# A change to a kernel

A Trainium2 kernel in raw Bass. Each change is traced through the code before it is run; then its result is given, and at the end why.

## The inputs

From the reference program:

~~~python
kernel_name = 'mk_rec_standalone_d1_rec_r8_14d24b'
~~~

The reference program's inputs, by name, type and shape:

~~~text
r_history_ids: int32 [512, 200]
r_history_mask: bool [512, 200]
r_target_ids: int32 [512]
L0_rec_emb: float32 [12500, 64]
L0_rec_W1a: float32 [256, 128]
L0_rec_b1a: float32 [128]
L0_rec_W2a: float32 [128, 1]
L0_rec_b2a: float32 [1]
L0_rec_W1p: float32 [256, 128]
L0_rec_b1p: float32 [128]
L0_rec_W2p: float32 [128, 1]
L0_rec_b2p: float32 [1]
~~~

## The kernel

This version passes the check below.

~~~python
from contextlib import ExitStack
import concourse.bass as bass
from concourse import mybir
F32 = mybir.dt.float32
I32 = mybir.dt.int32
U32 = mybir.dt.uint32
ALU = mybir.AluOpType
ACT = mybir.ActivationFunctionType
AX = mybir.AxisListType
P = 128
CHUNK = 8
HALF = 4
RING = 5
BLOCK = RING * CHUNK
NEG_MASK = -3e38
NEG_START = -1e37
def din_attention(nc, ids, mask, target, emb, w1a, b1a, w2a, b2a, w1p, b1p, w2p, b2p, out):
    B, T = ids.shape
    V, D = emb.shape
    H = w1a.shape[1]
    G = B // P
    N = T // BLOCK
    assert B == G * P and T == N * BLOCK and 2 * D == P and H == P
    with ExitStack() as ctx:
        def sb(name, shape, dt=F32):
            return ctx.enter_context(nc.sbuf_tensor(name, shape, dt))
        def psum(name, shape):
            return ctx.enter_context(nc.psum_tensor(name, shape, F32))
        def sem(name):
            return ctx.enter_context(nc.semaphore(name))
        raw_ids = sb("raw_ids", [P, G, T], I32)
        wrap = sb("wrap", [P, G * T])
        row_idx = sb("row_idx", [P, G * T + BLOCK], U32)
        raw_target = sb("raw_target", [P, G], I32)
        wrap_target = sb("wrap_target", [P, G])
        target_idx = sb("target_idx", [P, G], U32)
        mask_u8 = sb("mask_u8", [P, G, T], mybir.dt.uint8)
        neg_bias = sb("neg_bias", [P, G * T])
        ident = sb("ident", [P, P])
        w_feat = sb("w_feat", [P, H])
        w_diff = sb("w_diff", [D, H])
        w_target = sb("w_target", [D, H])
        wp_feat = sb("wp_feat", [P, H])
        wp_diff = sb("wp_diff", [D, H])
        wp_target = sb("wp_target", [D, H])
        w2a_sb = sb("w2a_sb", [H, 1])
        w2p_sb = sb("w2p_sb", [H, 1])
        b1a_sb = sb("b1a_sb", [H, 1])
        b1p_sb = sb("b1p_sb", [H, 1])
        b2a_sb = sb("b2a_sb", [P, 1])
        b2p_sb = sb("b2p_sb", [1, 1])
        t_rows = sb("t_rows", [P, G, D])
        t_cols = sb("t_cols", [D, G, P])
        c_row = sb("c_row", [H, G, P])
        idx = sb("idx", [P, BLOCK], U32)
        hist = sb("hist", [P, RING, CHUNK + 1, 2, D])
        neg_score = sb("neg_score", [P, RING, CHUNK + 1])
        prob = sb("prob", [P, RING, CHUNK + 1])
        count = sb("count", [P, RING, CHUNK + 1])
        prob_sum = sb("prob_sum", [P, CHUNK + 1])
        weighted = sb("weighted", [P, CHUNK + 1, D])
        feat = sb("feat", [P, 2, HALF, P])
        hidden = sb("hidden", [H, 2, HALF, P])
        relu = sb("relu", [H, 2, HALF, P])
        denom = sb("denom", [P, 1])
        inv = sb("inv", [P, 1])
        user = sb("user", [P, 2, D])
        user_feat = sb("user_feat", [P, P])
        user_relu = sb("user_relu", [H, P])
        logits = sb("logits", [1, B])
        ps_h = psum("ps_h", [P, 2, HALF, P])
        ps_hidden = psum("ps_hidden", [H, 2, HALF, P])
        ps_score = psum("ps_score", [P, 2, 512])
        ps_misc = psum("ps_misc", [P, 512])
        ps_pred = psum("ps_pred", [P, 512])
        ids_in, target_in, mask_in = sem("ids_in"), sem("target_in"), sem("mask_in")
        weights_in, out_stored = sem("weights_in"), sem("out_stored")
        zeroed, ident_ready = sem("zeroed"), sem("ident_ready")
        target_clamp, ids_clamp, mask_step = sem("target_clamp"), sem("ids_clamp"), sem("mask_step")
        target_idx_ready, targets_gathered = sem("target_idx_ready"), sem("targets_gathered")
        weights_folded, targets_transposed = sem("weights_folded"), sem("targets_transposed")
        t_cols_ready, c_row_product = sem("t_cols_ready"), sem("c_row_product")
        c_row_ready, constants_ready, state_reset = sem("c_row_ready"), sem("constants_ready"), sem("state_reset")
        idx_staged, chunk_begun = sem("idx_staged"), sem("chunk_begun")
        gathered = [sem(f"gathered{s}") for s in range(RING)]
        product_ready = sem("product_ready")
        h_transposed, feat_ready, hidden_product = sem("h_transposed"), sem("feat_ready"), sem("hidden_product")
        hidden_ready, relu_ready, scores_ready = sem("hidden_ready"), sem("relu_ready"), sem("scores_ready")
        neg_score_ready, max_ready, probs_ready = sem("neg_score_ready"), sem("max_ready"), sem("probs_ready")
        weighted_ready, sums_ready, denom_ready = sem("weighted_ready"), sem("sums_ready"), sem("denom_ready")
        user_ready, user_transposed, user_feat_ready = sem("user_ready"), sem("user_transposed"), sem("user_feat_ready")
        pred_product, pred_relu_ready, logit_product = sem("pred_product"), sem("pred_relu_ready"), sem("logit_product")
        logits_ready = sem("logits_ready")
        WEIGHT_LOADS = 14
        block = ctx.enter_context(nc.Block())
        @block.sync
        def _(sp):
            sp.dma_start(raw_target[:, :], target).then_inc(target_in, 16)
            sp.dma_start(raw_ids[:, :, :], ids.rearrange("(g p) t -> p g t", p=P)).then_inc(ids_in, 16)
            sp.dma_start(mask_u8[:, :, :], mask.rearrange("(g p) t -> p g t", p=P)).then_inc(mask_in, 16)
            for w1, feat_w, diff_w, target_w in ((w1a, w_feat, w_diff, w_target),
                                                 (w1p, wp_feat, wp_diff, wp_target)):
                sp.dma_start(feat_w[0:D, :], w1[0:D, :]).then_inc(weights_in, 16)
                sp.dma_start(target_w[:, :], w1[D:2 * D, :]).then_inc(weights_in, 16)
                sp.dma_start(diff_w[:, :], w1[2 * D:3 * D, :]).then_inc(weights_in, 16)
                sp.dma_start(feat_w[D:2 * D, :], w1[3 * D:4 * D, :]).then_inc(weights_in, 16)
            sp.dma_start(w2a_sb[:, :], w2a).then_inc(weights_in, 16)
            sp.dma_start(w2p_sb[:, :], w2p).then_inc(weights_in, 16)
            sp.dma_start(b1a_sb[:, :], b1a.rearrange("(h a) -> h a", a=1)).then_inc(weights_in, 16)
            sp.dma_start(b1p_sb[:, :], b1p.rearrange("(h a) -> h a", a=1)).then_inc(weights_in, 16)
            sp.dma_start(b2a_sb[:, :], b2a.rearrange("(h a) -> h a", a=1).broadcast_to([P, 1])).then_inc(weights_in, 16)
            sp.dma_start(b2p_sb[:, :], b2p.rearrange("(h a) -> h a", a=1)).then_inc(weights_in, 16)
            sp.wait_ge(logits_ready, G)
            sp.dma_start(out.rearrange("(a b) -> a b", a=1), logits[:, :]).then_inc(out_stored, 16)
            sp.wait_ge(out_stored, 16)
        @block.gpsimd
        def _(pool):
            nc.gpsimd.memset(ident[:, :], 0.0).then_inc(zeroed, 1)
            pool.wait_ge(zeroed, 1)
            nc.gpsimd.affine_select(out=ident[:, :], in_=ident[:, :], compare_op=ALU.not_equal, fill=1.0,
                                    base=0, pattern=[[-1, P]], channel_multiplier=1).then_inc(ident_ready, 1)
            pool.wait_ge(target_idx_ready, 1)
            for g in range(G):
                pool.indirect_dma_start(t_rows[:, g, :], None, emb,
                                        bass.IndirectOffsetOnAxis(target_idx[:, g:g + 1], 0)
                                        ).then_inc(targets_gathered, 16)
            with pool.Fori(0, G * N) as n:
                for s in range(RING):
                    pool.wait_ge(idx_staged, n * RING + (s + 1))
                    pool.sem_inc(chunk_begun)
                    for j in range(CHUNK):
                        col = s * CHUNK + j
                        pool.indirect_dma_start(hist[:, s, j, 0, :], None, emb,
                                                bass.IndirectOffsetOnAxis(idx[:, col:col + 1], 0)
                                                ).then_inc(gathered[s], 16)
        @block.tensor
        def _(pe):
            pe.wait_ge(ident_ready, 1)
            pe.wait_ge(targets_gathered, 16 * G)
            for g in range(G):
                last = nc.tensor.transpose(ps_misc[0:D, g * P:(g + 1) * P], t_rows[:, g, :], ident[:, :])
            last.then_inc(targets_transposed, 1)
            pe.wait_ge(weights_folded, 4)
            pe.wait_ge(t_cols_ready, 1)
            nc.tensor.matmul(ps_pred[:, :], w_target[:, :], t_cols[:, :, :].rearrange("d g p -> d (g p)"),
                             start=True, stop=True).then_inc(c_row_product, 1)
            pe.wait_ge(c_row_ready, 1)
            with pe.Fori(0, G) as g:
                with pe.Fori(0, N) as i:
                    n = g * N + i
                    first = n * (2 * RING)
                    for step in range(2 * RING + 2):
                        if 1 <= step <= 2 * RING:
                            half = (step - 1) % 2
                            pe.wait_ge(feat_ready, first + step)
                            if step >= 3:
                                pe.wait_ge(hidden_ready, first + (step - 2))
                            nc.tensor.matmul(ps_hidden[:, half, :, :].rearrange("h a b -> h (a b)"), w_feat[:, :],
                                             feat[:, half, :, :].rearrange("f a b -> f (a b)"),
                                             start=True, stop=True).then_inc(hidden_product, 1)
                        if step >= 2:
                            s, half = (step - 2) // 2, step % 2
                            pe.wait_ge(relu_ready, first + (step - 1))
                            if half == 0 and s >= 1:
                                pe.wait_ge(neg_score_ready, n * RING + s)
                            for j in range(HALF):
                                col = s * CHUNK + half * HALF + j
                                last = nc.tensor.matmul(ps_score[:, s % 2, col:col + 1], relu[:, half, j, :],
                                                        w2a_sb[:, :], start=True, stop=True)
                            last.then_inc(scores_ready, 1)
                        if step < 2 * RING:
                            s, half = step // 2, step % 2
                            if half == 0:
                                pe.wait_ge(gathered[s], (n + 1) * (16 * CHUNK))
                                pe.wait_ge(product_ready, n * RING + (s + 1))
                            if step >= 2:
                                pe.wait_ge(feat_ready, first + (step - 1))
                            for j in range(HALF):
                                last = nc.tensor.transpose(
                                    ps_h[:, half, j, :],
                                    hist[:, s, half * HALF + j, :, :].rearrange("p a d -> p (a d)"), ident[:, :])
                            last.then_inc(h_transposed, 1)
                pe.wait_ge(user_ready, (g + 1) * 2)
                nc.tensor.transpose(ps_misc[:, 0:P], user[:, :, :].rearrange("p a d -> p (a d)"), ident[:, :]
                                    ).then_inc(user_transposed, 1)
                nc.tensor.matmul(ps_pred[:, 0:P], wp_target[:, :],
                                 t_cols[:, bass.ds(g, 1), :].rearrange("d a p -> d (a p)"), start=True, stop=False)
                pe.wait_ge(user_feat_ready, g + 1)
                nc.tensor.matmul(ps_pred[:, 0:P], wp_feat[:, :], user_feat[:, :],
                                 start=False, stop=True).then_inc(pred_product, 1)
                pe.wait_ge(pred_relu_ready, g + 1)
                nc.tensor.matmul(ps_misc[0:1, P:2 * P], w2p_sb[:, :], user_relu[:, :],
                                 start=True, stop=True).then_inc(logit_product, 1)
        @block.scalar
        def _(act):
            act.wait_ge(c_row_product, 1)
            act.wait_ge(weights_in, 16 * WEIGHT_LOADS)
            nc.scalar.activation(c_row[:, :, :].rearrange("h g p -> h (g p)"), ps_pred[:, :], ACT.Identity,
                                 bias=b1a_sb[:, 0:1]).then_inc(c_row_ready, 1)
            with act.Fori(0, G) as g:
                with act.Fori(0, N) as i:
                    n = g * N + i
                    first = n * (2 * RING)
                    def relus(q):
                        act.wait_ge(hidden_ready, first + (q + 1))
                        if q >= 2:
                            act.wait_ge(scores_ready, first + (q - 1))
                        nc.scalar.activation(relu[:, q % 2, :, :], hidden[:, q % 2, :, :], ACT.Relu
                                             ).then_inc(relu_ready, 1)
                    def probs(s):
                        act.wait_ge(max_ready, n * RING + (s + 1))
                        nc.scalar.activation(prob[:, s, :], neg_score[:, s, :], ACT.Exp, scale=-1.0,
                                             bias=neg_score[:, (s + 1) % RING, CHUNK:CHUNK + 1]
                                             ).then_inc(probs_ready, 1)
                    def features(q):
                        act.wait_ge(h_transposed, first + (q + 1))
                        if q >= 2:
                            act.wait_ge(hidden_product, first + (q - 1))
                        nc.scalar.copy(feat[:, q % 2, :, :], ps_h[:, q % 2, :, :]).then_inc(feat_ready, 1)
                    for step in range(2 * RING + 2):
                        if 1 <= step <= 2 * RING:
                            relus(step - 1)
                        if step < 2 * RING:
                            features(step)
                        if step >= 3 and step % 2 == 1:
                            probs((step - 3) // 2)
                act.wait_ge(user_transposed, g + 1)
                nc.scalar.copy(user_feat[:, :], ps_misc[:, 0:P]).then_inc(user_feat_ready, 1)
                act.wait_ge(pred_product, g + 1)
                nc.scalar.activation(user_relu[:, :], ps_pred[:, 0:P], ACT.Relu,
                                     bias=b1p_sb[:, 0:1]).then_inc(pred_relu_ready, 1)
                act.wait_ge(logit_product, g + 1)
                nc.scalar.activation(logits[0:1, bass.ds(g * P, P)], ps_misc[0:1, P:2 * P], ACT.Identity,
                                     bias=b2p_sb[0:1, 0:1]).then_inc(logits_ready, 1)
        @block.vector
        def _(dve):
            def clamp(raw, wrapped, done, steps, before):
                nc.vector.tensor_scalar(wrapped, raw, 0, V, ALU.is_lt, ALU.mult).then_inc(steps, 1)
                dve.wait_ge(steps, before + 1)
                nc.vector.tensor_tensor(wrapped, wrapped, raw, ALU.add).then_inc(steps, 1)
                dve.wait_ge(steps, before + 2)
                return nc.vector.tensor_scalar(done, wrapped, 0, V - 1, ALU.max, ALU.min)
            dve.wait_ge(target_in, 16)
            clamp(raw_target[:, :], wrap_target[:, :], target_idx[:, :], target_clamp, 0
                  ).then_inc(target_idx_ready, 1)
            dve.wait_ge(ids_in, 16)
            flat_ids = raw_ids[:, :, :].rearrange("p g t -> p (g t)")
            clamp(flat_ids[:, 0:BLOCK], wrap[:, 0:BLOCK], row_idx[:, 0:BLOCK], ids_clamp, 0).then_inc(ids_clamp, 1)
            dve.wait_ge(ids_clamp, 3)
            nc.vector.tensor_copy(idx[:, :], row_idx[:, 0:BLOCK]).then_inc(idx_staged, RING)
            clamp(flat_ids[:, BLOCK:], wrap[:, BLOCK:], row_idx[:, BLOCK:G * T], ids_clamp, 3).then_inc(ids_clamp, 1)
            nc.vector.memset(row_idx[:, G * T:], 0).then_inc(ids_clamp, 1)
            dve.wait_ge(ids_clamp, 7)
            dve.wait_ge(weights_in, 16 * WEIGHT_LOADS)
            for feat_w, diff_w, target_w in ((w_feat, w_diff, w_target), (wp_feat, wp_diff, wp_target)):
                nc.vector.tensor_tensor(feat_w[0:D, :], feat_w[0:D, :], diff_w[:, :], ALU.add
                                        ).then_inc(weights_folded, 1)
                nc.vector.tensor_tensor(target_w[:, :], target_w[:, :], diff_w[:, :], ALU.subtract
                                        ).then_inc(weights_folded, 1)
            dve.wait_ge(mask_in, 16)
            nc.vector.tensor_scalar(neg_bias[:, :], mask_u8[:, :, :].rearrange("p g t -> p (g t)"),
                                    NEG_MASK, -NEG_MASK, ALU.mult, ALU.add).then_inc(mask_step, 1)
            dve.wait_ge(mask_step, 1)
            nc.vector.tensor_scalar(neg_bias[:, :], neg_bias[:, :], b2a_sb[:, 0:1], None, ALU.subtract
                                    ).then_inc(mask_step, 1)
            dve.wait_ge(mask_step, 2)
            nc.vector.memset(count[:, :, :], 1.0).then_inc(constants_ready, 1)
            dve.wait_ge(targets_transposed, 1)
            nc.vector.tensor_copy(t_cols[:, :, :].rearrange("d g p -> d (g p)"), ps_misc[0:D, :]
                                  ).then_inc(t_cols_ready, 1)
            dve.wait_ge(constants_ready, 1)
            dve.wait_ge(c_row_ready, 1)
            with dve.Fori(0, G) as g:
                nc.vector.memset(hist[:, 0, CHUNK, 0, :], 0.0).then_inc(state_reset, 1)
                nc.vector.memset(count[:, 0, CHUNK:CHUNK + 1], 0.0).then_inc(state_reset, 1)
                nc.vector.memset(neg_score[:, 0, CHUNK:CHUNK + 1], -NEG_START).then_inc(state_reset, 1)
                with dve.Fori(0, N) as i:
                    n = g * N + i
                    first = n * (2 * RING)
                    chunks = n * RING
                    def products(s):
                        dve.wait_ge(gathered[s], (n + 1) * (16 * CHUNK))
                        nc.vector.tensor_tensor(hist[:, s, 0:CHUNK, 1, :], hist[:, s, 0:CHUNK, 0, :],
                                                t_rows[:, bass.ds(g, 1), :].broadcast_to([P, CHUNK, D]),
                                                ALU.mult).then_inc(product_ready, 1)
                    def hidden_sum(q):
                        dve.wait_ge(hidden_product, first + (q + 1))
                        if q >= 2:
                            dve.wait_ge(relu_ready, first + (q - 1))
                        nc.vector.tensor_tensor(hidden[:, q % 2, :, :], ps_hidden[:, q % 2, :, :],
                                                c_row[:, bass.ds(g, 1), :].broadcast_to([H, HALF, P]), ALU.add).then_inc(hidden_ready, 1)
                    def maximum(s):
                        if s == 0:
                            dve.wait_ge(state_reset, (g + 1) * 3)
                        dve.wait_ge(scores_ready, first + (2 * s + 2))
                        nc.vector.scalar_tensor_tensor(
                            out=neg_score[:, s, 0:CHUNK], in0=ps_score[:, s % 2, s * CHUNK:(s + 1) * CHUNK],
                            scalar=-1.0, in1=neg_bias[:, bass.ds(n * BLOCK + s * CHUNK, CHUNK)],
                            op0=ALU.mult, op1=ALU.add).then_inc(neg_score_ready, 1)
                        dve.wait_ge(neg_score_ready, chunks + (s + 1))
                        nc.vector.tensor_reduce(neg_score[:, (s + 1) % RING, CHUNK:CHUNK + 1], neg_score[:, s, :],
                                                AX.X, ALU.min).then_inc(max_ready, 1)
                    def running_sums(s):
                        dve.wait_ge(probs_ready, chunks + (s + 1))
                        nc.vector.tensor_tensor(weighted[:, :, :], hist[:, s, :, 0, :],
                                                prob[:, s, :].unsqueeze(2).broadcast_to([P, CHUNK + 1, D]), ALU.mult
                                                ).then_inc(weighted_ready, 1)
                        nc.vector.tensor_tensor_reduce(
                            out=prob_sum[:, :], in0=prob[:, s, :], in1=count[:, s, :], scale=1.0, scalar=0.0,
                            op0=ALU.mult, op1=ALU.add,
                            accum_out=count[:, (s + 1) % RING, CHUNK:CHUNK + 1]).then_inc(sums_ready, 1)
                        dve.wait_ge(weighted_ready, chunks + (s + 1))
                        nc.vector.tensor_reduce(hist[:, (s + 1) % RING, CHUNK, 0, :],
                                                weighted[:, :, :].rearrange("p j d -> p d j"),
                                                AX.X, ALU.add).then_inc(sums_ready, 1)
                        nc.vector.tensor_copy(idx[:, s * CHUNK:(s + 1) * CHUNK],
                                              row_idx[:, bass.ds((n + 1) * BLOCK + s * CHUNK, CHUNK)]
                                              ).then_inc(idx_staged, 1)
                        dve.wait_ge(sums_ready, (chunks + (s + 1)) * 2)
                    for step in range(2 * RING + 2):
                        if step < 2 * RING and step % 2 == 0:
                            products(step // 2)
                        if 1 <= step <= 2 * RING:
                            hidden_sum(step - 1)
                        if step >= 3 and step % 2 == 1:
                            maximum((step - 3) // 2)
                            running_sums((step - 3) // 2)
                nc.vector.tensor_scalar(denom[:, :], count[:, 0, CHUNK:CHUNK + 1], 1e-8, None, ALU.max
                                        ).then_inc(denom_ready, 1)
                dve.wait_ge(denom_ready, g * 2 + 1)
                nc.vector.reciprocal(inv[:, :], denom[:, :]).then_inc(denom_ready, 1)
                dve.wait_ge(denom_ready, g * 2 + 2)
                nc.vector.tensor_scalar(user[:, 0, :], hist[:, 0, CHUNK, 0, :], inv[:, 0:1], None, ALU.mult
                                        ).then_inc(user_ready, 1)
                dve.wait_ge(user_ready, g * 2 + 1)
                nc.vector.tensor_tensor(user[:, 1, :], user[:, 0, :],
                                        t_rows[:, bass.ds(g, 1), :].rearrange("p a d -> p (a d)"), ALU.mult
                                        ).then_inc(user_ready, 1)
def kernel(**inputs):
    import numpy as np
    import concourse.bacc as bacc
    from concourse import mybir as mb
    from concourse.bass_utils import run_bass_kernel_spmd
    nc = bacc.Bacc("TRN2", target_bir_lowering=False, num_devices=1)
    order = ["r_history_ids", "r_history_mask", "r_target_ids", "L0_rec_emb", "L0_rec_W1a", "L0_rec_b1a",
             "L0_rec_W2a", "L0_rec_b2a", "L0_rec_W1p", "L0_rec_b1p", "L0_rec_W2p", "L0_rec_b2p"]
    arrays, args = {}, []
    for name in order:
        a = np.ascontiguousarray(inputs[name])
        if name == "r_target_ids":
            a = np.ascontiguousarray(a.reshape(-1, P).T)
        arrays[name] = a
        args.append(nc.dram_tensor(name, a.shape, mb.dt.from_np(a.dtype), kind="ExternalInput").ap())
    out = nc.dram_tensor("logits_out", (inputs["r_target_ids"].shape[0],), mb.dt.float32,
                         kind="ExternalOutput").ap()
    din_attention(nc, *args, out)
    r = run_bass_kernel_spmd(nc, [arrays], core_ids=[0])
    return r.results[0]["logits_out"]
~~~

## The check

Each version is built for the chip and then run in the instruction-level simulator with its race detector on. The run must end, and the outputs must be finite and agree with the reference within bounds. A version can fail by a data race, a semaphore race, a deadlock, NaN or inf, wrong values, a read of memory that it has not written, or a refusal by the build. The simulator fills memory that was never written with NaN and refuses most reads of bytes that still belong to an earlier tile. The race detector takes semaphore waits and drains, with what follows from them, as order. Queue order serves between TensorE's matmuls and transposes, except in the row-tile case below; on another engine it does not order a compute instruction's write after an earlier compute instruction's read, whatever the distance. It also counts as data races, when nothing orders them, two engines on one PSUM bank and 32-partition quadrant, reads included; two matmuls from different row tiles of one tiling mode into one bank and quadrant; and two Pool instructions in which different Q7 cores both read or both write the same 16 partitions, the cores being counted from each operand's start partition. A wait on an engine's compute instruction covers its earlier compute instructions. Most reads of SBUF or PSUM bytes last written under another tensor's name are refused, padding included.

## Change 1, to the kernel above

~~~diff
--- before.py
+++ after.py
@@ -43,15 +43,15 @@
         wp_feat = sb("wp_feat", [P, H])
         wp_diff = sb("wp_diff", [D, H])
         wp_target = sb("wp_target", [D, H])
-        w2a_sb = sb("w2a_sb", [H, 1])
+        w2a_row = sb("w2a_row", [P, H])
         w2p_sb = sb("w2p_sb", [H, 1])
-        b1a_sb = sb("b1a_sb", [H, 1])
+        b1a_row = sb("b1a_row", [P, H])
         b1p_sb = sb("b1p_sb", [H, 1])
         b2a_sb = sb("b2a_sb", [P, 1])
         b2p_sb = sb("b2p_sb", [1, 1])
         t_rows = sb("t_rows", [P, G, D])
         t_cols = sb("t_cols", [D, G, P])
-        c_row = sb("c_row", [H, G, P])
+        c_row = sb("c_row", [P, G, H])
         idx = sb("idx", [P, BLOCK], U32)
         hist = sb("hist", [P, RING, CHUNK + 1, 2, D])
         neg_score = sb("neg_score", [P, RING, CHUNK + 1])
@@ -60,8 +60,9 @@
         prob_sum = sb("prob_sum", [P, CHUNK + 1])
         weighted = sb("weighted", [P, CHUNK + 1, D])
         feat = sb("feat", [P, 2, HALF, P])
-        hidden = sb("hidden", [H, 2, HALF, P])
-        relu = sb("relu", [H, 2, HALF, P])
+        hidden = sb("hidden", [P, 2, HALF, H])
+        relu_w2 = sb("relu_w2", [P, CHUNK, H])
+        neg_dot = sb("neg_dot", [P, RING, CHUNK])
         denom = sb("denom", [P, 1])
         inv = sb("inv", [P, 1])
         user = sb("user", [P, 2, D])
@@ -69,8 +70,7 @@
         user_relu = sb("user_relu", [H, P])
         logits = sb("logits", [1, B])
         ps_h = psum("ps_h", [P, 2, HALF, P])
-        ps_hidden = psum("ps_hidden", [H, 2, HALF, P])
-        ps_score = psum("ps_score", [P, 2, 512])
+        ps_hidden = psum("ps_hidden", [P, 2, HALF, H])
         ps_misc = psum("ps_misc", [P, 512])
         ps_pred = psum("ps_pred", [P, 512])
         ids_in, target_in, mask_in = sem("ids_in"), sem("target_in"), sem("mask_in")
@@ -85,7 +85,7 @@
         gathered = [sem(f"gathered{s}") for s in range(RING)]
         product_ready = sem("product_ready")
         h_transposed, feat_ready, hidden_product = sem("h_transposed"), sem("feat_ready"), sem("hidden_product")
-        hidden_ready, relu_ready, scores_ready = sem("hidden_ready"), sem("relu_ready"), sem("scores_ready")
+        hidden_ready, dots_ready, w2a_negated = sem("hidden_ready"), sem("dots_ready"), sem("w2a_negated")
         neg_score_ready, max_ready, probs_ready = sem("neg_score_ready"), sem("max_ready"), sem("probs_ready")
         weighted_ready, sums_ready, denom_ready = sem("weighted_ready"), sem("sums_ready"), sem("denom_ready")
         user_ready, user_transposed, user_feat_ready = sem("user_ready"), sem("user_transposed"), sem("user_feat_ready")
@@ -104,9 +104,10 @@
                 sp.dma_start(target_w[:, :], w1[D:2 * D, :]).then_inc(weights_in, 16)
                 sp.dma_start(diff_w[:, :], w1[2 * D:3 * D, :]).then_inc(weights_in, 16)
                 sp.dma_start(feat_w[D:2 * D, :], w1[3 * D:4 * D, :]).then_inc(weights_in, 16)
-            sp.dma_start(w2a_sb[:, :], w2a).then_inc(weights_in, 16)
+            sp.dma_start(w2a_row[:, :], w2a.rearrange("h a -> a h").broadcast_to([P, H])).then_inc(weights_in, 16)
             sp.dma_start(w2p_sb[:, :], w2p).then_inc(weights_in, 16)
-            sp.dma_start(b1a_sb[:, :], b1a.rearrange("(h a) -> h a", a=1)).then_inc(weights_in, 16)
+            sp.dma_start(b1a_row[:, :], b1a.rearrange("(a h) -> a h", a=1).broadcast_to([P, H])
+                         ).then_inc(weights_in, 16)
             sp.dma_start(b1p_sb[:, :], b1p.rearrange("(h a) -> h a", a=1)).then_inc(weights_in, 16)
             sp.dma_start(b2a_sb[:, :], b2a.rearrange("(h a) -> h a", a=1).broadcast_to([P, 1])).then_inc(weights_in, 16)
             sp.dma_start(b2p_sb[:, :], b2p.rearrange("(h a) -> h a", a=1)).then_inc(weights_in, 16)
@@ -142,32 +143,25 @@
             last.then_inc(targets_transposed, 1)
             pe.wait_ge(weights_folded, 4)
             pe.wait_ge(t_cols_ready, 1)
-            nc.tensor.matmul(ps_pred[:, :], w_target[:, :], t_cols[:, :, :].rearrange("d g p -> d (g p)"),
-                             start=True, stop=True).then_inc(c_row_product, 1)
+            for g in range(G):
+                last = nc.tensor.matmul(ps_pred[:, g * H:(g + 1) * H], t_cols[:, g, :], w_target[:, :],
+                                        start=True, stop=True)
+            last.then_inc(c_row_product, 1)
             pe.wait_ge(c_row_ready, 1)
             with pe.Fori(0, G) as g:
                 with pe.Fori(0, N) as i:
                     n = g * N + i
                     first = n * (2 * RING)
-                    for step in range(2 * RING + 2):
-                        if 1 <= step <= 2 * RING:
+                    for step in range(2 * RING + 1):
+                        if step >= 1:
                             half = (step - 1) % 2
                             pe.wait_ge(feat_ready, first + step)
                             if step >= 3:
                                 pe.wait_ge(hidden_ready, first + (step - 2))
-                            nc.tensor.matmul(ps_hidden[:, half, :, :].rearrange("h a b -> h (a b)"), w_feat[:, :],
-                                             feat[:, half, :, :].rearrange("f a b -> f (a b)"),
-                                             start=True, stop=True).then_inc(hidden_product, 1)
-                        if step >= 2:
-                            s, half = (step - 2) // 2, step % 2
-                            pe.wait_ge(relu_ready, first + (step - 1))
-                            if half == 0 and s >= 1:
-                                pe.wait_ge(neg_score_ready, n * RING + s)
                             for j in range(HALF):
-                                col = s * CHUNK + half * HALF + j
-                                last = nc.tensor.matmul(ps_score[:, s % 2, col:col + 1], relu[:, half, j, :],
-                                                        w2a_sb[:, :], start=True, stop=True)
-                            last.then_inc(scores_ready, 1)
+                                last = nc.tensor.matmul(ps_hidden[:, half, j, :], feat[:, half, j, :], w_feat[:, :],
+                                                        start=True, stop=True)
+                            last.then_inc(hidden_product, 1)
                         if step < 2 * RING:
                             s, half = step // 2, step % 2
                             if half == 0:
@@ -193,20 +187,10 @@
                                  start=True, stop=True).then_inc(logit_product, 1)
         @block.scalar
         def _(act):
-            act.wait_ge(c_row_product, 1)
-            act.wait_ge(weights_in, 16 * WEIGHT_LOADS)
-            nc.scalar.activation(c_row[:, :, :].rearrange("h g p -> h (g p)"), ps_pred[:, :], ACT.Identity,
-                                 bias=b1a_sb[:, 0:1]).then_inc(c_row_ready, 1)
             with act.Fori(0, G) as g:
                 with act.Fori(0, N) as i:
                     n = g * N + i
                     first = n * (2 * RING)
-                    def relus(q):
-                        act.wait_ge(hidden_ready, first + (q + 1))
-                        if q >= 2:
-                            act.wait_ge(scores_ready, first + (q - 1))
-                        nc.scalar.activation(relu[:, q % 2, :, :], hidden[:, q % 2, :, :], ACT.Relu
-                                             ).then_inc(relu_ready, 1)
                     def probs(s):
                         act.wait_ge(max_ready, n * RING + (s + 1))
                         nc.scalar.activation(prob[:, s, :], neg_score[:, s, :], ACT.Exp, scale=-1.0,
@@ -217,13 +201,11 @@
                         if q >= 2:
                             act.wait_ge(hidden_product, first + (q - 1))
                         nc.scalar.copy(feat[:, q % 2, :, :], ps_h[:, q % 2, :, :]).then_inc(feat_ready, 1)
-                    for step in range(2 * RING + 2):
-                        if 1 <= step <= 2 * RING:
-                            relus(step - 1)
-                        if step < 2 * RING:
-                            features(step)
-                        if step >= 3 and step % 2 == 1:
-                            probs((step - 3) // 2)
+                    for q in range(2 * RING):
+                        features(q)
+                        if q % 2 == 1 and q >= 3:
+                            probs((q - 3) // 2)
+                    probs(RING - 1)
                 act.wait_ge(user_transposed, g + 1)
                 nc.scalar.copy(user_feat[:, :], ps_misc[:, 0:P]).then_inc(user_feat_ready, 1)
                 act.wait_ge(pred_product, g + 1)
@@ -257,6 +239,7 @@
                                         ).then_inc(weights_folded, 1)
                 nc.vector.tensor_tensor(target_w[:, :], target_w[:, :], diff_w[:, :], ALU.subtract
                                         ).then_inc(weights_folded, 1)
+            nc.vector.tensor_scalar(w2a_row[:, :], w2a_row[:, :], -1.0, None, ALU.mult).then_inc(w2a_negated, 1)
             dve.wait_ge(mask_in, 16)
             nc.vector.tensor_scalar(neg_bias[:, :], mask_u8[:, :, :].rearrange("p g t -> p (g t)"),
                                     NEG_MASK, -NEG_MASK, ALU.mult, ALU.add).then_inc(mask_step, 1)
@@ -269,7 +252,12 @@
             nc.vector.tensor_copy(t_cols[:, :, :].rearrange("d g p -> d (g p)"), ps_misc[0:D, :]
                                   ).then_inc(t_cols_ready, 1)
             dve.wait_ge(constants_ready, 1)
+            dve.wait_ge(c_row_product, 1)
+            nc.vector.tensor_tensor(c_row[:, :, :], ps_pred[:, :].rearrange("p (g h) -> p g h", g=G),
+                                    b1a_row[:, :].unsqueeze(1).broadcast_to([P, G, H]), ALU.add
+                                    ).then_inc(c_row_ready, 1)
             dve.wait_ge(c_row_ready, 1)
+            dve.wait_ge(w2a_negated, 1)
             with dve.Fori(0, G) as g:
                 nc.vector.memset(hist[:, 0, CHUNK, 0, :], 0.0).then_inc(state_reset, 1)
                 nc.vector.memset(count[:, 0, CHUNK:CHUNK + 1], 0.0).then_inc(state_reset, 1)
@@ -283,20 +271,26 @@
                         nc.vector.tensor_tensor(hist[:, s, 0:CHUNK, 1, :], hist[:, s, 0:CHUNK, 0, :],
                                                 t_rows[:, bass.ds(g, 1), :].broadcast_to([P, CHUNK, D]),
                                                 ALU.mult).then_inc(product_ready, 1)
-                    def hidden_sum(q):
+                    def half_scores(q):
+                        half, slot = q % 2, q * HALF % CHUNK
                         dve.wait_ge(hidden_product, first + (q + 1))
-                        if q >= 2:
-                            dve.wait_ge(relu_ready, first + (q - 1))
-                        nc.vector.tensor_tensor(hidden[:, q % 2, :, :], ps_hidden[:, q % 2, :, :],
-                                                c_row[:, bass.ds(g, 1), :].broadcast_to([H, HALF, P]), ALU.add).then_inc(hidden_ready, 1)
+                        nc.vector.tensor_tensor(hidden[:, half, :, :], ps_hidden[:, half, :, :],
+                                                c_row[:, bass.ds(g, 1), :].broadcast_to([P, HALF, H]), ALU.add
+                                                ).then_inc(hidden_ready, 1)
+                        dve.wait_ge(hidden_ready, first + (q + 1))
+                        for j in range(HALF):
+                            last = nc.vector.scalar_tensor_tensor(
+                                out=relu_w2[:, slot + j, :], in0=hidden[:, half, j, :], scalar=0.0,
+                                in1=w2a_row[:, :], op0=ALU.max, op1=ALU.mult,
+                                accum_out=neg_dot[:, q // 2, slot + j:slot + j + 1])
+                        last.then_inc(dots_ready, 1)
                     def maximum(s):
                         if s == 0:
                             dve.wait_ge(state_reset, (g + 1) * 3)
-                        dve.wait_ge(scores_ready, first + (2 * s + 2))
-                        nc.vector.scalar_tensor_tensor(
-                            out=neg_score[:, s, 0:CHUNK], in0=ps_score[:, s % 2, s * CHUNK:(s + 1) * CHUNK],
-                            scalar=-1.0, in1=neg_bias[:, bass.ds(n * BLOCK + s * CHUNK, CHUNK)],
-                            op0=ALU.mult, op1=ALU.add).then_inc(neg_score_ready, 1)
+                        dve.wait_ge(dots_ready, first + (2 * s + 2))
+                        nc.vector.tensor_tensor(neg_score[:, s, 0:CHUNK], neg_dot[:, s, :],
+                                                neg_bias[:, bass.ds(n * BLOCK + s * CHUNK, CHUNK)], ALU.add
+                                                ).then_inc(neg_score_ready, 1)
                         dve.wait_ge(neg_score_ready, chunks + (s + 1))
                         nc.vector.tensor_reduce(neg_score[:, (s + 1) % RING, CHUNK:CHUNK + 1], neg_score[:, s, :],
                                                 AX.X, ALU.min).then_inc(max_ready, 1)
@@ -317,14 +311,12 @@
                                               row_idx[:, bass.ds((n + 1) * BLOCK + s * CHUNK, CHUNK)]
                                               ).then_inc(idx_staged, 1)
                         dve.wait_ge(sums_ready, (chunks + (s + 1)) * 2)
-                    for step in range(2 * RING + 2):
-                        if step < 2 * RING and step % 2 == 0:
-                            products(step // 2)
-                        if 1 <= step <= 2 * RING:
-                            hidden_sum(step - 1)
-                        if step >= 3 and step % 2 == 1:
-                            maximum((step - 3) // 2)
-                            running_sums((step - 3) // 2)
+                    for s in range(RING):
+                        products(s)
+                        half_scores(2 * s)
+                        half_scores(2 * s + 1)
+                        maximum(s)
+                        running_sums(s)
                 nc.vector.tensor_scalar(denom[:, :], count[:, 0, CHUNK:CHUNK + 1], 1e-8, None, ALU.max
                                         ).then_inc(denom_ready, 1)
                 dve.wait_ge(denom_ready, g * 2 + 1)
~~~

### Trace

1. The diff, hunk by hunk.
- Buffers: `w2a_sb`/`b1a_sb` [H,1] become `w2a_row`/`b1a_row` [P,H]. `c_row` becomes [P,G,H], and `hidden` becomes [P,2,HALF,H]. `relu` is replaced by `relu_w2` [P,CHUNK,H] and `neg_dot` [P,RING,CHUNK].
- PSUM: `ps_hidden` is [P,2,HALF,H] and `ps_score` (2 banks) goes.
- Semaphores: `relu_ready` and `scores_ready` go; `dots_ready` and `w2a_negated` come.
- Sync: two loads become partition broadcasts, with still 14 increments on `weights_in`.
- Tensor: G matmuls fill `ps_pred`. The block loop has 11 steps, with four matmuls per half into `ps_hidden` and no score matmul.
- Scalar: the `c_row` activation and `relus` go. The loop becomes `features(q)` for q = 0..9, with `probs` after odd q >= 3 and a last `probs(4)`.
- Vector: negation of `w2a_row`; the `c_row` add; `half_scores` replaces `hidden_sum`; `maximum` reads `neg_dot`. The loop becomes, per s, products, two half_scores, maximum, running_sums.

2. Setup loads. `w2a` is [H,1], rearranged to [1,H] and broadcast to [P,H]; the source repeats, and a DMA source may do so. The load count is 8 + 6 = 14 and `WEIGHT_LOADS` is 14. The vector engine passes `wait_ge(weights_in, 16 * WEIGHT_LOADS)` before it negates `w2a_row` in place, and `wait_ge(w2a_negated, 1)` precedes the first use.

3. `c_row`. `ps_pred` holds 512 columns and `t_cols` is copied from 512 columns, so G = 4 and g*H runs 0, 128, 256, 384. Each matmul gives t_cols[:,g,:].T @ w_target, which is [P,H] with candidates on partitions: the right orientation. The vector add waits on `c_row_product`, takes one PSUM input and one SBUF input, and writes `c_row`. The tensor engine waits on `c_row_ready` before its next use of `ps_pred`. Closed.

4. Removed scalar wait. The scalar engine no longer waits on `weights_in`, yet it reads `b1p_sb` and `b2p_sb`. Is that ordered? It waits on `pred_product` first. The tensor engine reaches that after `wait_ge(weights_folded, 4)`, whose increments follow the vector wait on `weights_in` = 224. The chain covers all 14 loads.

5. `ps_hidden` reuse. One half is 4*128*4 = 2048 bytes, one bank. At step 3 (q=2) the tensor engine waits for `hidden_ready` first+1, the read of q=0. At step 10 (q=9) it waits for first+8, the read of q=7. For q=0 and 1 of a following block no such wait is printed. However, step 0 there waits for `product_ready` (n+1)*5+1, and that vector instruction comes after the q=8 and q=9 reads, so a wait on it covers them. No bank conflict arises here.

6. Vector buffers. `half_scores(2)` rewrites `hidden[:,0]`, read at q=0 by four `scalar_tensor_tensor`. Between them `maximum(0)` runs `wait_ge(dots_ready, first + 2)`, which covers those reads. The same wait orders the writes of `relu_w2` slots 0..3 and 4..7 against their next use. `neg_dot[:, s, :]` is next written one block later, after the wait on `neg_score_ready` for its reader. The read of `hidden` after its write has `wait_ge(hidden_ready, first + (q + 1))`.

7. Score sign and operands. max(hidden,0) * (-w2a), summed over H, is the negated dot, and `neg_bias` is added: the old formula. All tensor inputs of the dot are in SBUF from partition 0. Whether the accumulator adds when `op1` is mult is builder behaviour that the Trainium skill does not say; the name and usage suggest a sum.

8. Progress, by hand, for g=0, n=0, first=0. Does every wait get its increment? The vector engine runs `products(0)`: `product_ready`=1. The tensor engine at step 0 passes `product_ready` >= 1 and transposes q=0: `h_transposed`=1. Scalar `features(0)`: `feat_ready`=1. Tensor step 1: matmuls for q=0 give `hidden_product`=1, then the transposes of q=1 give `h_transposed`=2. Scalar `features(1)`: `feat_ready`=2. Vector `half_scores(0)` passes.

9. Tensor step 2: waits `feat_ready` >= 2, runs matmuls of q=1, giving `hidden_product`=2. Then step 2 has half 0, s=1: `pe.wait_ge(product_ready, n * RING + (s + 1))` demands 2. `product_ready` is 1.

10. Vector: `half_scores(1)` passes with `hidden_product`=2, so `dots_ready`=2. `maximum(0)` passes; `max_ready`=1. `running_sums(0)` begins with `dve.wait_ge(probs_ready, chunks + (s + 1))`, demanding 1. Only afterwards does the loop come to `products(1)`, the sole source of `product_ready`=2.

11. Scalar: after `features(1)`, q=1 fails the test `q % 2 == 1 and q >= 3`, so no probs call. Next is `features(2)`, whose first line `act.wait_ge(h_transposed, first + (q + 1))` demands 3. `probs(0)` sits behind both `features(2)` and `features(3)`.

12. Is there another supplier? `h_transposed`=3 comes only from the transposes of tensor step 2, which stand behind `product_ready` >= 2 (step 9). `product_ready`=2 stands behind `probs_ready` >= 1 (step 10). `probs_ready`=1 stands behind `h_transposed` >= 3 (step 11). Each engine takes its own stream in order, so the ring is closed. Final values: `h_transposed` 2, `product_ready` 1, `probs_ready` 0, `max_ready` 1.

13. Comparison with the order before. There, the vector engine ran `products(1)` at step 2, before `maximum(0)` and `running_sums(0)` at step 3, so `product_ready` reached 2 ahead of the probability wait. The new vector loop drops that lead while the scalar loop keeps `probs` two features late. The gather queue plays no part: all five `idx_staged` increments come at the start.

14. Space. `relu_w2` takes the 4 KiB that `relu` had, and the two weight rows add about 1 KiB; PSUM falls from 8 banks to 6. Growth is small.

15. Weighing. Nothing before the stall, through `max_ready`=1, shows an unordered access or an unwritten read. The cycle is in the first block, does not depend on timing, and happens on every schedule. A builder refusal over the accumulating `scalar_tensor_tensor` is the only earlier possibility, and no printed line supports it. The forecast is a deadlock among the scalar, tensor and vector engines at the second chunk.

Verdict before the run: it deadlocks (chance of passing: 2 in 100).

### Result

The version deadlocked.

~~~text
DeadlockException: Deadlock detected!
simulate(): machine quiescent with 9 timeline(s) still parked — deadlock:
  Core 0: ACT waits for PE, PE waits for DVE, DVE waits for ACT.
  The program has branches, so an instruction said to be still to come may never run.
  Core 0: ACT is stuck at I-474 (EventSemaphore, just before kernel.py:203): h_transposed (Sem127) is 2 and must be >= 3. PE I-283 (Matmult, kernel.py:173) adds 1 on each pass of its loop, and PE is stuck in that loop at I-308; 9 more instructions would add to it.
  Core 0: PE is stuck at I-308 (EventSemaphore, just before kernel.py:173): product_ready (Sem126) is 1 and must be >= 2. DVE I-615 (TensorTensor, kernel.py:271) adds 1 on each pass of its loop, and DVE is stuck in that loop at I-668; 4 more instructions would add to it.
  Core 0: DVE is stuck at I-668 (TensorTensor, kernel.py:299): probs_ready (Sem135) is 0 and must be >= 1. ACT I-486 (Activation, kernel.py:196) would add 1, but comes 6 instructions after I-474, where ACT is stuck; 4 more instructions would add to it.
  Core 0: SP is stuck at I-70 (DMACopy, kernel.py:115): logits_ready (Sem145) is 0 and must be >= 4. ACT I-548 (Activation, kernel.py:215) would add 1, but comes 39 instructions after I-474, where ACT is stuck.
  Core 0: PL is stuck at I-102 (EventSemaphor
~~~

## Trying a fix

Step 12 found this ring: `h_transposed` 2 of 3 on ACT, `product_ready` 1 of 2 on PE, `probs_ready` 0 of 1 on DVE, as printed. A repair must issue `products(s + 1)` before `running_sums(s)`, restoring the lead that step 13 names. The message is cut at PL.

~~~diff
--- before.py
+++ after.py
@@ -312,8 +312,10 @@
                                               ).then_inc(idx_staged, 1)
                         dve.wait_ge(sums_ready, (chunks + (s + 1)) * 2)
+                    products(0)
                     for s in range(RING):
-                        products(s)
                         half_scores(2 * s)
                         half_scores(2 * s + 1)
+                        if s + 1 < RING:
+                            products(s + 1)
                         maximum(s)
                         running_sums(s)
~~~

With `product_ready` at 2 before `probs_ready` is awaited, PE transposes q=2 and q=3, so ACT reaches `probs(0)`; later chunks repeat this. Each block still makes five products, and `products(0)` still follows the last PSUM reads of the block before. The early product writes only the second half of the next slot's rows, after its gather. The main risk left is a fault the deadlock hid, such as what `accum_out` computes with `op1` multiply. Chance of passing: 88 in 100.

The patched version passed the check.

The run confirms that the ring is gone and that no race or wrong value was hidden behind it; the patched version was not run on a chip. The patch cures the fault and keeps the whole change. "A repair must issue `products(s + 1)` before `running_sums(s)`" is too strong: ACT's loop is another place, where `probs(s)` could come directly after `features(2 * s + 1)`.

## Why change 1 failed

The rule comes from the code and the message: three in-order streams deadlock when each waits for an increment that stands behind another's wait. Before the change ACT also ran `features(3)` ahead of `probs(0)`; what protected it was `products(1)` at step 2 of the vector loop. A chip would likely hang too (not run), since the Trainium skill's page "Debugging Trainium Hangs" names an unsatisfiable set of semaphore waits as a cause.

The trace in hindsight. The forecast was right. Steps 8 to 12 decided it, and step 13 rightly finds what was lost, the early `products(1)`.
Step 7 rested on a guess that `accum_out` with `op1=ALU.mult` sums. The build accepted it, and the patched version keeps those lines and passed, so the check's values bear the sum out. That pass also supports the closings of steps 3 to 6 under the checker: the patch moves only the calls of `products`, and `products(0)` still opens each block, as step 5 needs.

To carry over. When a software pipeline is flattened on one engine, list for each wait which call on each other engine supplies it and what stands ahead of that call. Moving `products(s + 1)` behind `running_sums(s)` is safe only if the peer engine does not need the next chunk before it issues `probs(s)`.
